# A change to a kernel

A Trainium2 kernel in Tile for eight cores. Each change is traced through the code before it is run; then its result is given, and at the end why.

## The inputs

The reference program's inputs, by name, type and shape, before any split over the cores:

~~~text
x: bfloat16 [128, 64, 128]
ctx_1024: bfloat16 [128, 64, 128]
L0_attn_Wq: bfloat16 [128, 1024]
L0_attn_bq: bfloat16 [1024]
L0_attn_Wk: bfloat16 [128, 1024]
L0_attn_bk: bfloat16 [1024]
L0_attn_Wv: bfloat16 [128, 1024]
L0_attn_bv: bfloat16 [1024]
L0_attn_Wproj: bfloat16 [1024, 128]
L0_attn_bproj: bfloat16 [128]
L0_attn_wq_feat: bfloat16 [64, 32]
L0_attn_wk_feat: bfloat16 [64, 32]
L0_xattn_Wq: bfloat16 [128, 128]
L0_xattn_bq: bfloat16 [128]
L0_xattn_Wk: bfloat16 [128, 128]
L0_xattn_bk: bfloat16 [128]
L0_xattn_Wv: bfloat16 [128, 128]
L0_xattn_bv: bfloat16 [128]
L0_xattn_Wo: bfloat16 [128, 128]
L0_xattn_bo: bfloat16 [128]
L0_ffn_W_fc: bfloat16 [512, 128]
L0_ffn_ln_w: bfloat16 [512]
L0_ffn_ln_b: bfloat16 [512]
L0_ffn_W_proj: bfloat16 [128, 512]
~~~

## The kernel

This version passes the check below.

~~~python
from functools import cache
import ml_dtypes
import numpy as np
from concourse import mybir
from concourse.libnrt import (PhysicalAddress, get_dma_mask_from_physical, logical_to_physical_core_id)
F32 = mybir.dt.float32
BF = mybir.dt.bfloat16
ACT = mybir.ActivationFunctionType
ALU = mybir.AluOpType
AX = mybir.AxisListType
_C = ("core_a", "core_b", "hbm")
def input_shard_spec():
    return {"x": (_C, None, None), "ctx_1024": (_C, None, None)}
@cache
def _routes():
    res = []
    for par in (0, 1):
        phys = [logical_to_physical_core_id(lg, par, trn_type="TRN2") for lg in range(128)]
        m = {}
        for lg, ph in enumerate(phys):
            c = lg - lg % 8
            tot = sum(bin(get_dma_mask_from_physical(phys[c + r], phys[c])).count("1") for r in range(1, 8))
            m[ph] = (lg % 8, PhysicalAddress.from_phys(phys[c]), get_dma_mask_from_physical(ph, phys[c]), tot)
        res.append(m)
    return res
def _tables():
    p = np.arange(128)
    cols = {}
    cols["idn"] = np.eye(128)
    cols["cen"] = np.eye(128) - 1.0 / 128
    cols["par2"] = (p[:, None] // 64 == np.arange(2)[None])
    cols["jh"] = (p[:, None] // 8 % 4 == np.arange(4)[None])
    cols["jm"] = -1.0 * (p[:, None] % 4 == np.arange(4)[None])
    cols["tm"] = -1e-6 * (p[:, None] // 16 == np.arange(4)[None])
    cols["mh"] = -0.5 * np.ones((128, 4))
    g = np.arange(16)
    cols["hm"] = ((np.arange(4)[:, None] == g[None] // 4)[None] & (p[:, None, None] // 32 == g[None, None] % 4)).reshape(128, 64)
    c = np.arange(8)
    cols["vm"] = (g[None, None] == (2 * c[None, :] + p[:, None] // 64)[:, :, None]).reshape(128, 128)
    cols["hb"] = (p[:, None] // 8 == g[None])
    cols["hh"] = (p[:, None] // 8 == p[None] // 8)
    cols["sel"] = (p[:, None, None] % 32 == (2 * np.arange(2)[:, None] + np.arange(128)[None] // 64)[None]).reshape(128, 256)
    off, o = {}, 0
    for k, v in cols.items():
        off[k] = (o, o + v.shape[1])
        o += v.shape[1]
    tab = np.concatenate([v.astype(np.float32) for v in cols.values()], axis=1).astype(ml_dtypes.bfloat16)
    return tab, off
def kernel(tc, ins, outs):
    nc = tc.nc
    out = outs[0]
    NOSYNC = mybir.DependencyInfo(mybir.DependencyClass.NoSync, mybir.DependencyReason.DATA)
    V, S, P, T = nc.vector, nc.scalar, nc.gpsimd, nc.tensor
    from contextlib import ExitStack
    with ExitStack() as st:
        cst = st.enter_context(tc.sbuf_pool(name="cst", bufs=1))
        big = st.enter_context(tc.sbuf_pool(name="big", bufs=1))
        hp = st.enter_context(tc.sbuf_pool(name="hp", bufs=2))
        up = st.enter_context(tc.sbuf_pool(name="up", bufs=4))
        psp = [st.enter_context(tc.psum_pool(name=f"psp{i}", bufs=n)) for i, n in enumerate((3, 3, 2))]
        cur = [0]
        chain = {}
        def ps(shape=(128, 512), dt=F32, pool=None):
            return psp[cur[0] if pool is None else pool].tile(list(shape), dt, tag="ps", name="ps")
        def dep(a, b):
            tc.add_manual_dep(a, b.name, NOSYNC, reason="order")
        def mm(key, o, l, r, start=True, stop=True, chk=False):
            i = T.matmul(o, lhsT=l, rhs=r, start=start, stop=stop, skip_group_check=chk)
            i = i.ins
            if key is not None:
                k = id(key)
                if k in chain:
                    dep(i, chain[k][1])
                chain[k] = (key, i)
            return i
        def tr(o, i, idn):
            return T.transpose(o, i, idn)
        blk = tc.block(name="main", schedule_with_timeline_sim=True)
        blk.__enter__()
        S.preload_act_table_set("natural_log_exp_and_others")
        xin = ins["x"][:, :, :].rearrange("b s d -> (b s) d")
        cin = ins["ctx_1024"][:, :, :].rearrange("b s d -> (b s) d")
        x_nat = big.tile([128, 8, 128], BF, name="x_nat")
        c_nat = big.tile([128, 8, 128], BF, name="c_nat")
        wk_n = big.tile([128, 1024], BF, name="wk_n")
        wq_n = big.tile([128, 1024], BF, name="wq_n")
        wv_n = big.tile([128, 1024], BF, name="wv_n")
        wp_n = big.tile([128, 8, 128], BF, name="wp_n")
        rows = cst.tile([64, 128], BF, name="rows")
        rows2 = cst.tile([64, 128], BF, name="rows2")
        wf = cst.tile([128, 2, 32], BF, name="wf")
        xw = big.tile([128, 4, 128], BF, name="xw")
        wfc = big.tile([128, 4, 128], BF, name="wfc")
        wpr = big.tile([128, 512], BF, name="wpr")
        tab_np, off = _tables()
        NT = tab_np.shape[1]
        tab_d = nc.inline_tensor(tab_np, name="tab_d")
        tab = cst.tile([128, NT], BF, name="tab")
        cut = off["hh"][0]
        xv = xin.rearrange("(t p) d -> p t d", p=128)
        R_BQ, R_BK, R_XQ, R_XK, R_BV, R_BP, R_XV, R_XO, R_LW, R_LB, NR = 0, 8, 16, 17, 18, 26, 27, 28, 29, 33, 37
        P.memset(rows[:], 0.0)
        P.memset(rows2[:], 0.0)
        def rowload(eng, nm, r0, n):
            eng.dma_start(out=(rows if r0 < R_BV else rows2)[r0:r0 + n, :], in_=ins[nm][:].rearrange("(r f) -> r f", r=n))
        nc.sync.dma_start(out=wk_n[:], in_=ins["L0_attn_Wk"][:, :])
        nc.scalar.dma_start(out=tab[:, 0:cut], in_=tab_d[:, 0:cut])
        for qi, nm in ((1, "L0_attn_wk_feat"), (0, "L0_attn_wq_feat")):
            for j in range(2):
                P.dma_start(out=wf[64 * j:64 * j + 64, qi, :], in_=ins[nm][:, :])
        nc.sync.dma_start(out=x_nat[:], in_=xv)
        nc.scalar.dma_start(out=wq_n[:], in_=ins["L0_attn_Wq"][:, :])
        nc.sync.dma_start(out=c_nat[:], in_=cin.rearrange("(t p) d -> p t d", p=128))
        rowload(nc.scalar, "L0_attn_bq", R_BQ, 8)
        rowload(nc.scalar, "L0_attn_bk", R_BK, 8)
        for i, nm in enumerate(("L0_xattn_Wq", "L0_xattn_Wk", "L0_xattn_Wv", "L0_xattn_Wo")):
            nc.sync.dma_start(out=xw[:, i, :], in_=ins[nm][:, :])
        rowload(nc.scalar, "L0_xattn_bq", R_XQ, 1)
        rowload(nc.scalar, "L0_xattn_bk", R_XK, 1)
        nc.sync.dma_start(out=tab[:, cut:NT], in_=tab_d[:, cut:NT])
        nc.sync.dma_start(out=wv_n[:], in_=ins["L0_attn_Wv"][:, :])
        nc.sync.dma_start(out=wp_n[:], in_=ins["L0_attn_Wproj"][:, :].rearrange("(c p) d -> p c d", p=128))
        rowload(nc.sync, "L0_attn_bv", R_BV, 8)
        rowload(nc.sync, "L0_attn_bproj", R_BP, 1)
        rowload(nc.sync, "L0_xattn_bv", R_XV, 1)
        rowload(nc.sync, "L0_xattn_bo", R_XO, 1)
        nc.sync.dma_start(out=wfc[:], in_=ins["L0_ffn_W_fc"][:, :].rearrange("(c p) d -> p c d", p=128))
        nc.sync.dma_start(out=wpr[:], in_=ins["L0_ffn_W_proj"][:, :])
        rowload(nc.sync, "L0_ffn_ln_w", R_LW, 4)
        rowload(nc.sync, "L0_ffn_ln_b", R_LB, 4)
        def tb(nm):
            return tab[:, off[nm][0]:off[nm][1]]
        E = cst.tile([64, 4, 4, 128], BF, name="E")
        P.tensor_copy(out=E[:].rearrange("k t g (j f) -> k (t g j) f", f=32),
                      in_=tab[0:64, 0:64].unsqueeze(2).to_broadcast([64, 64, 32]))
        idn, cen, par2 = tb("idn"), tb("cen"), tb("par2")
        hm = tb("hm").rearrange("p (g h) -> p g h", g=4)
        vm, hb, hh = tb("vm").rearrange("p (c h) -> p c h", c=8), tb("hb"), tb("hh")
        sel = tb("sel").rearrange("p (a m) -> p a m", a=2)
        f0, f1 = off["jh"][0], off["mh"][1]
        tabf = cst.tile([128, f1 - f0], F32, name="tabf")
        V.tensor_copy(out=tabf[:], in_=tab[:, f0:f1])
        jh, jm, tm, mhalf = (tabf[:, off[k][0] - f0:off[k][1] - f0] for k in ("jh", "jm", "tm", "mh"))
        EB = cst.tile([128, 4, 128], BF, name="EB")
        P.memset(EB[:], 0.0)
        BO = cst.tile([128, 128], BF, name="BO")
        P.memset(BO[:], 0.0)
        L0 = cst.tile([128, 128], BF, name="L0")
        P.memset(L0[:], 0.0)
        P.memset(L0[0:1, :], 1.0)
        bvbd = big.tile([128, 8, 65], BF, name="bvbd")
        onesc = cst.tile([128, 128], BF, name="onesc")
        P.memset(onesc[:], -1.0)
        ones32 = cst.tile([128, 128], F32, name="ones32")
        P.memset(ones32[:], 1.0)
        RT, mx = [], []
        for H in range(2):
            r_ = cst.tile([128, 128], BF, name=f"RT{H}")
            P.memset(r_[64:128, :], 1.0)
            RT.append(r_)
            m_ = cst.tile([128, 4, 4, 32], BF, name=f"mx{H}")
            P.memset(m_[:], 0.0)
            mx.append(m_)
        vaug = big.tile([128, 16, 8, 9], BF, name="vaug")
        P.memset(vaug[:], 1.0)
        wc = big.tile([128, 4, 130], BF, name="wc")
        P.memset(wc[:], 1.0)
        PARTS = [(0, 0, 4), (1, 0, 2), (1, 2, 2)]
        z3s = {}
        for k, n in (((0, 0), 4), ((1, 0), 2), ((1, 2), 2)):
            z3s[k] = big.tile([128, n, 129], F32, name=f"z3_{k[0]}{k[1]}")
            P.memset(z3s[k][:, :, 128:129], 128e-5 ** 0.5)
        epsc = cst.tile([128, 1], F32, name="epsc")
        P.memset(epsc[:], 1e-5)
        every = [big.tile([128, 7, 128 * n], BF, name=f"every{i}") for i, (_, _, n) in enumerate(PARTS)]
        dni, ksi = [], []
        late, lastpow = [None], [None]
        def evac(o, i, on):
            i = (S.copy if on == "S" else V.tensor_copy)(out=o, in_=i)
            if on == "V":
                late[0] = i.ins
        def trans8(src_of, n=8):
            p = ps((128, n, 128), BF)
            for i in range(n):
                tr(p[:, i, :], src_of(i), idn)
            return p
        xT = big.tile([128, 1024], BF, name="xT")
        wT = {}
        def wtrans(nm, wn):
            p = trans8(lambda i: wn[:, 128 * i:128 * i + 128])
            w = big.tile([128, 8, 128], BF, name="wT" + nm)
            (S.copy if nm == "v" else V.tensor_copy)(out=w[:], in_=p[:])
            wT[nm] = w
        def xtrans(H):
            p = trans8(lambda i: x_nat[:, 4 * H + i, :], 4)
            (V.tensor_copy if H else S.copy)(out=xT[:].rearrange("d (t p) -> d t p", t=8)[:, 4 * H:4 * H + 4], in_=p[:])
        wkf = big.tile([128, 512], BF, name="wkf")
        wqf = big.tile([128, 512], BF, name="wqf")
        def fold(nm, qi, dst):
            for j in range(2):
                p = ps((128, 8, 32))
                sl = slice(64 * j, 64 * j + 64)
                for c in range(8):
                    mm(None, p[:, c, :], wT[nm][sl, c, :], wf[sl, qi, :])
                (V.tensor_copy if j else S.copy)(out=dst[:].rearrange("d (c j f) -> d j c f", c=8, j=2)[:, j], in_=p[:])
        cols = cst.tile([128, 64], F32, name="cols")
        colb = cst.tile([128, 64], BF, name="colb")
        bqk = cst.tile([128, 4], F32, name="bqk")
        bqi = []
        cq = cst.tile([128, 64], BF, name="cq")
        xqk = cst.tile([128, 2], F32, name="xqk")
        def rowcols():
            p = ps((128, 64), BF)
            tr(p[:], rows[:], idn[0:64, 0:64])
            V.tensor_copy(out=xqk[:], in_=p[:, R_XQ:R_XK + 1])
            V.tensor_copy(out=cq[:], in_=p[:])
        def qkbias():
            p = ps()
            for c in range(8):
                for j in range(2):
                    i = 2 * (c % 2) + j
                    sl = slice(64 * j, 64 * j + 64)
                    o = p[32 * i:32 * i + 32, c // 2:c // 2 + 1]
                    mm(p, o, wf[sl, 0, :], cq[sl, R_BQ + c:R_BQ + c + 1], True, False)
                    mm(p, o, wf[sl, 1, :], cq[sl, R_BK + c:R_BK + c + 1], False, True)
            bqi.append(V.tensor_copy(out=bqk[:], in_=p[:, 0:4]).ins)
        def smallcols():
            p = ps((128, 64), BF)
            tr(p[:], rows2[:], idn[0:64, 0:64])
            V.tensor_copy(out=cols[:], in_=p[:])
            V.tensor_copy(out=colb[:], in_=p[:])
        Mh = big.tile([128, 16, 128], BF, name="Mh")
        bvi = []
        def mprep():
            wpm = cst.tile([128, 8], F32, name="wpm")
            dep(V.tensor_reduce(out=wpm[:], in_=wp_n[:], axis=AX.X, op=ALU.add).ins, dni[0])
            P.tensor_scalar(out=wpm[:], in0=wpm[:], scalar1=1.0 / 128, scalar2=None, op0=ALU.mult)
            wp_c = big.tile([128, 8, 128], BF, name="wp_c")
            bvi.append(P.tensor_tensor(out=wp_c[:], in0=wp_n[:], in1=wpm[:].unsqueeze(2).to_broadcast([128, 8, 128]),
                                          op=ALU.subtract).ins)
            return wp_c
        def mprep2(wp_c):
            for j in range(2):
                for hf in range(2):
                    p = ps((128, 4, 128))
                    for i in range(4):
                        c = 4 * hf + i
                        mm(None, p[:, i, :], wT["v"][64 * j:64 * j + 64, c, :], wp_c[64 * j:64 * j + 64, c, :])
                    dst = Mh[:].rearrange("d (c j) o -> d j c o", j=2)[:, j, 4 * hf:4 * hf + 4, :]
                    (V.tensor_copy if hf else S.copy)(out=dst, in_=p[:])
        def bprep(wp_c):
            P.tensor_tensor(out=bvbd[:, :, 0:64].rearrange("p c (t h) -> p c t h", t=4),
                            in0=colb[:, R_BV:R_BV + 8].unsqueeze(2).unsqueeze(3).to_broadcast([128, 8, 4, 16]),
                            in1=vm.unsqueeze(2).to_broadcast([128, 8, 4, 16]), op=ALU.mult)
            P.tensor_copy(out=bvbd[:, :, 64], in_=colb[:, R_BV:R_BV + 8])
            p = ps()
            for c in range(8):
                mm(p, p[0:65, 0:128], bvbd[:, c, :], wp_c[:, c, :], c == 0, c == 7, True)
            mm(p, p[64:65, 0:128], colb[:, R_BP:R_BP + 1], cen, False, True, True)
            V.tensor_tensor(out=EB[0:64], in0=p[0:64, 0:128].unsqueeze(1).to_broadcast([64, 4, 128]),
                            in1=tm[0:64].unsqueeze(2).to_broadcast([64, 4, 128]), op=ALU.mult)
            S.copy(out=EB[64:65], in_=p[64:65, 0:128].unsqueeze(1).to_broadcast([1, 4, 128]))
        xwT = big.tile([128, 4, 128], BF, name="xwT")
        cT = big.tile([128, 1024], BF, name="cT")
        KT = big.tile([128, 16, 64], BF, name="KT")
        Kbd = big.tile([128, 16, 4, 64], BF, name="Kbd")
        WQ, WK, WV, WO = range(4)
        bq_s = cst.tile([128, 1], F32, name="bq_s")
        sm = 8.0 ** -0.5
        def xprep():
            p = trans8(lambda i: xw[:, i, :], 3)
            V.tensor_copy(out=xwT[:, 0:3, :], in_=p[:])
        def xprep_o():
            p = ps()
            mm(None, p[:, 0:128], xw[:, WO, :], cen)
            V.tensor_copy(out=xwT[:, WO, :], in_=p[:, 0:128])
        def cprep():
            p = trans8(lambda i: c_nat[:, i, :])
            V.tensor_copy(out=cT[:].rearrange("d (t p) -> d t p", t=8), in_=p[:])
        def kproj():
            for hf in range(2):
                p = ps()
                mm(None, p[:], xwT[:, WK, :], cT[:, 512 * hf:512 * hf + 512])
                S.activation(out=KT[:, 8 * hf:8 * hf + 8, :].rearrange("p b k -> p (b k)"), in_=p[:], func=ACT.Identity,
                             bias=xqk[:, 1:2], scale=1.0)
        flag = cst.tile([1, 1], mybir.dt.int32, name="flag")
        qb = cst.tile([1, 1], F32, name="qb")
        def gram():
            p = ps()
            mm(None, p[:, 0:128], xwT[:, WQ, :], xwT[:, WQ, :])
            gm = cst.tile([128, 128], F32, name="gm")
            st2 = cst.tile([128, 2], F32, name="st2")
            V.tensor_tensor(out=gm[:], in0=p[:, 0:128], in1=hh, op=ALU.mult)
            V.tensor_reduce(out=st2[:, 0:1], in_=gm[:], axis=AX.X, op=ALU.add, apply_absolute_value=True)
            V.tensor_tensor(out=st2[:, 1:2], in0=xqk[:, 0:1], in1=xqk[:, 0:1], op=ALU.mult)
            st2b = cst.tile([128, 2], BF, name="st2b")
            V.tensor_scalar(out=st2b[:], in0=st2[:], scalar1=1.01, scalar2=None, op0=ALU.mult)
            return st2b
        def gram2(st2b):
            p = ps((128, 2, 128))
            for i in range(2):
                mm(None, p[0:1, i, :], st2b[:, i:i + 1], idn)
            m2 = cst.tile([1, 2], F32, name="mq2")
            V.tensor_reduce(out=m2[:], in_=p[0:1], axis=AX.X, op=ALU.max)
            V.tensor_scalar(out=qb[:], in0=m2[:, 0:1], scalar1=143.0 / 88.0, scalar2=m2[:, 1:2], op0=ALU.mult, op1=ALU.add)
        def scorebound():
            ksq = cst.tile([128, 1024], BF, name="ksq")
            kt = KT[:].rearrange("p b k -> p (b k)")
            for hf in range(2):
                sl = slice(512 * hf, 512 * hf + 512)
                ki = V.tensor_tensor(out=ksq[:, sl], in0=kt[:, sl], in1=kt[:, sl], op=ALU.mult)
            dep(ksi[0], ki.ins)
            p = ps((128, 8, 16))
            for t in range(8):
                mm(None, p[:, t, :], ksq[:, 128 * t:128 * t + 128], hb)
            st1 = cst.tile([128, 1], F32, name="st1")
            st1b = cst.tile([128, 1], BF, name="st1b")
            V.tensor_reduce(out=st1[:], in_=p[:].rearrange("p t h -> p (t h)"), axis=AX.X, op=ALU.max)
            V.tensor_scalar(out=st1b[:], in0=st1[:], scalar1=1.01, scalar2=None, op0=ALU.mult)
            return st1b
        def scorebound2(st1b):
            p = ps()
            mm(None, p[0:1, 0:128], st1b[:], idn)
            m1 = cst.tile([1, 1], F32, name="mk1")
            V.tensor_reduce(out=m1[:], in_=p[0:1, 0:128], axis=AX.X, op=ALU.max)
            (V.tensor_scalar(out=flag[:], in0=m1[:], scalar1=qb[:], scalar2=4900.0 / 11.0, op0=ALU.mult,
                                       op1=ALU.is_le).ins)
        def xprep2():
            P.tensor_scalar(out=bq_s[:], in0=xqk[:, 0:1], scalar1=sm, scalar2=None, op0=ALU.mult)
            for hf in range(2):
                for j in range(4):
                    ki = V.tensor_scalar(out=Kbd[:, 8 * hf:8 * hf + 8, j, :], in0=KT[:, 8 * hf:8 * hf + 8, :],
                                         scalar1=jh[:, j:j + 1], scalar2=None, op0=ALU.mult)
                    dep(ki.ins, late[0])
                p = ps((128, 8, 8, 8))
                for i in range(8):
                    b = 8 * hf + i
                    for jj in range(2):
                        mm(None, p[64 * jj:64 * jj + 64, i], cT[:, 64 * b:64 * b + 64],
                           xwT[:, WV, :].rearrange("c (g j d) -> c j g d", g=8, j=2)[:, jj])
                evac(vaug[:, 8 * hf:8 * hf + 8, :, 0:8], p[:], "VS"[hf])
            p = ps()
            mm(p, p[0:1, 0:128], colb[:, R_XO:R_XO + 1], cen, True, False)
            mm(p, p[0:1, 0:128], colb[:, R_XV:R_XV + 1], xwT[:, WO, :], False, True)
            V.tensor_copy(out=BO[0:1, :], in_=p[0:1, 0:128])
        cb = cst.tile([128, 128], F32, name="cb")
        hmn = cst.tile([128, 128], F32, name="hmn")
        def fprep():
            asum = cst.tile([128, 2], F32, name="asum")
            ai = V.tensor_reduce(out=asum[:, 0:1], in_=wfc[:].rearrange("p c d -> p (c d)"), axis=AX.X, op=ALU.add,
                            apply_absolute_value=True)
            dep(ai.ins, late[0])
            ai = V.tensor_reduce(out=asum[:, 1:2], in_=wpr[:], axis=AX.X, op=ALU.add, apply_absolute_value=True)
            dep(ai.ins, late[0])
            return asum
        def fprep1(asum):
            p = ps()
            mm(None, p[:, 0:2], ones32[:], asum[:])
            thr = cst.tile([128, 2], F32, name="thr")
            nth = cst.tile([128, 2], F32, name="nth")
            V.tensor_scalar(out=thr[:], in0=p[:, 0:2], scalar1=0.5 / 65536, scalar2=0.5e-6, op0=ALU.mult, op1=ALU.add)
            V.tensor_scalar(out=nth[:], in0=thr[:], scalar1=-1.0, scalar2=None, op0=ALU.mult)
            return thr, nth
        def fprep1b(tn):
            thr, nth = tn
            tern = []
            for i, w in ((0, wfc[:].rearrange("p c d -> p (c d)")), (1, wpr[:])):
                a = cst.tile([128, 512], BF, name=f"ta{i}")
                b = cst.tile([128, 512], BF, name=f"tb{i}")
                q = cst.tile([128, 512], BF, name=f"tq{i}")
                V.tensor_scalar(out=a[:], in0=w, scalar1=thr[:, i:i + 1], scalar2=None, op0=ALU.is_gt)
                V.tensor_scalar(out=b[:], in0=w, scalar1=nth[:, i:i + 1], scalar2=None, op0=ALU.is_lt)
                P.tensor_tensor(out=q[:], in0=a[:], in1=b[:], op=ALU.subtract)
                tern.append(q)
            return tern
        wfpT = big.tile([128, 8, 128], BF, name="wfpT")
        wfT, wpT = wfpT[:, 0:4, :].rearrange("d c h -> d (c h)"), wfpT[:, 4:8, :]
        wpc = big.tile([128, 4, 128], BF, name="wpc")
        lnbb = cst.tile([128, 4, 128], BF, name="lnbb")
        def fprep2(tern):
            p = trans8(lambda i: tern[i // 4][:, 128 * (i % 4):128 * (i % 4) + 128])
            p2 = ps()
            for c in range(4):
                mm(None, p2[:, c:c + 1], tern[1][:, 128 * c:128 * c + 128], onesc[:, 0:1])
            return p, p2
        def fprep2b(pp):
            p, p2 = pp
            V.tensor_copy(out=wfpT[:], in_=p[:])
            wbar = cst.tile([128, 4], F32, name="wbar")
            V.tensor_scalar(out=wbar[:], in0=p2[:, 0:4], scalar1=1.0 / 128, scalar2=None, op0=ALU.mult)
            bc = [128, 4, 128]
            P.tensor_tensor(out=wpc[:], in0=wpT, in1=wbar[:].unsqueeze(2).to_broadcast(bc), op=ALU.add)
            P.tensor_tensor(out=wc[:, :, 0:128], in0=wpc[:], in1=cols[:, R_LW:R_LW + 4].unsqueeze(2).to_broadcast(bc), op=ALU.mult)
            P.tensor_copy(out=lnbb[:], in_=colb[:, R_LB:R_LB + 4].unsqueeze(2).to_broadcast(bc))
        def fprep3():
            p = ps()
            for c in range(4):
                mm(p, p[:, 0:128], onesc[:], wc[:, c, 0:128], c == 0, c == 3)
            V.tensor_copy(out=hmn[:], in_=p[:, 0:128])
            p = ps()
            for c in range(4):
                mm(p, p[:, 0:128], lnbb[:, c, :], wpc[:, c, :], c == 0, c == 3)
            V.tensor_copy(out=cb[:], in_=p[:, 0:128])
        def rsqrt(v, nm, n=4, eps=None):
            y = hp.tile([128, n], F32, name=f"rs_y{nm}{n}")
            if eps is not None:
                P.tensor_scalar(out=v[:], in0=v[:], scalar1=eps, scalar2=None, op0=ALU.add)
            lastpow[0] = P.tensor_tensor(out=y[:], in0=v[:], in1=mhalf[:, 0:n], op=ALU.pow).ins
            return y
        def lnstat(zs, n):
            ss = hp.tile([128, n], F32, name=f"lss{n}")
            for u in range(n):
                junk = up.tile([128, 129], BF, name="lj3")
                if n == 4:
                    V.scalar_tensor_tensor(out=junk[:], in0=zs[:, u, :], scalar=1.0 / 128, in1=zs[:, u, :], op0=ALU.mult,
                                           op1=ALU.mult, accum_out=ss[:, u:u + 1])
                    continue
                S.activation(out=junk[:], in_=zs[:, u, :], func=ACT.Square, scale=128.0 ** -0.5,
                             accum_out=ss[:, u:u + 1])
            return rsqrt(ss, "l", n)
        def lnmul(zs, rs, dst, n=4):
            n = dst.shape[1]
            V.tensor_tensor(out=dst, in0=zs, in1=rs[:].unsqueeze(2).to_broadcast([128, n, 128]), op=ALU.mult)
        def lnorm(zs, dst, act):
            ss = hp.tile([128, 4], F32, name="lsn")
            for u in range(4):
                junk = up.tile([128, 128], BF, name="lj")
                S.activation(out=junk[:], in_=zs[:, u, :], func=ACT.Square, scale=128.0 ** -0.5, accum_out=ss[:, u:u + 1])
            if act:
                rs = hp.tile([128, 4], F32, name="lrs")
                S.activation(out=rs[:], in_=ss[:], func=ACT.Ln, bias=epsc[:], scale=1.0)
                S.activation(out=rs[:], in_=rs[:], func=ACT.Exp, scale=-0.5)
            else:
                rs = rsqrt(ss, "l", 4, 1e-5)
            lnmul(zs[:], rs, dst)
        kp = big.tile([128, 8, 512], BF, name="kp")
        qp = big.tile([128, 4, 1024], BF, name="qp")
        GT = big.tile([128, 16, 16, 32], BF, name="GT")
        CP = big.tile([128, 16, 4, 128], BF, name="CP")
        x1T, x1s, x2s, qns, QTs, KSs, Rs, xcs, x2Ts, x2cs, gTs, FY, Oss = ([None] * 2 for _ in range(13))
        Sps, zos, sqs, ycs = {}, {}, {}, []
        last_exp = [None]
        def attn_k(H, ts=range(4)):
            for tH in ts:
                t = 4 * H + tH
                p = ps()
                mm(None, p[:], xT[:, 128 * t:128 * t + 128], wkf[:])
                S.activation(out=kp[:, t, :], in_=p[:], func=ACT.Exp)
        def attn_q(H, gs=range(4)):
            T0 = 512 * H
            for g in gs:
                p = ps()
                mm(None, p[:], wqf[:, 128 * g:128 * g + 128], xT[:, T0:T0 + 512])
                S.activation(out=qp[:, g, T0:T0 + 512], in_=p[:], func=ACT.Exp, bias=bqk[:, g:g + 1], scale=1.0)
        def attn_g(H, on, tHs=range(4)):
            for tH in tHs:
                t = 4 * H + tH
                for par in range(2):
                    p = ps()
                    sl = slice(64 * par, 64 * par + 64)
                    mm(None, p[:], x_nat[sl, t, :], kp[sl, t, :])
                    evac(GT[:, 2 * t + par].rearrange("d h f -> d (h f)"), p[:], on[2 * tH + par])
        def attn_ks(H):
            p = ps((128, 8, 4))
            for tH in range(4):
                for g in range(4):
                    mm(None, p[:, 2 * tH:2 * tH + 2, g], kp[:, 4 * H + tH, 128 * g:128 * g + 128], par2)
            KS = hp.tile([128, 8, 4, 16], BF, name="KS")
            ksi.append(V.tensor_tensor(out=KS[:], in0=p[:].unsqueeze(3).to_broadcast([128, 8, 4, 16]),
                                       in1=hm.unsqueeze(1).to_broadcast([128, 8, 4, 16]), op=ALU.mult).ins)
            KSs[H] = KS
        def attn_d(H):
            T0, KS = 512 * H, KSs[H]
            p = ps((128, 4, 16))
            for b in range(8):
                par = b % 2
                for g in range(4):
                    mm(p, p[64 * par:64 * par + 64, b // 2, :], qp[:, g, T0 + 64 * b:T0 + 64 * b + 64], KS[:, b, g, :],
                       g == 0, g == 3)
            dn = hp.tile([128, 64], F32, name="dn")
            (V.tensor_scalar(out=dn[:], in0=p[:].rearrange("p t h -> p (t h)"), scalar1=1e-6, scalar2=None,
                                       op0=ALU.add).ins)
            R = hp.tile([128, 64], BF, name="R")
            with nc.allow_low_precision(reason="bf16 operand"):
                dni.append(V.reciprocal(out=R[:], in_=dn[:]).ins)
            Rs[H] = R
        def attn_rt(H):
            R = Rs[H]
            p = ps((64, 128), BF)
            tr(p[:], R[:], idn)
            (V.tensor_copy if H else S.copy)(out=RT[H][0:64, :], in_=p[:])
        def attn_e(H):
            T0 = 512 * H
            qn = hp.tile([128, 4, 512], BF, name="qn")
            for g in range(4):
                p = ps((128, 4, 128))
                for tH in range(4):
                    mm(None, p[:, tH, :], E[:, tH, g, :], RT[H][0:64, :])
                V.tensor_tensor(out=qn[:, g, :], in0=qp[:, g, T0:T0 + 512], in1=p[:].rearrange("p t k -> p (t k)"),
                                op=ALU.mult)
            qns[H] = qn
        def attn_c(H, on, bs=range(8)):
            for b in bs:
                bb = 8 * H + b
                p = ps((128, 4, 128))
                for g in range(4):
                    for i in range(4):
                        mm(None, p[32 * i:32 * i + 32, g, :], GT[:, bb, 4 * g + i, :], Mh[:, 4 * g + i, :])
                evac(CP[:, bb], p[:], on[b])
        def attn_z1(H):
            zos[H] = z = ps((128, 4, 128))
            for tH in range(4):
                t = 4 * H + tH
                mm(z, z[:, tH, :], xT[:, 128 * t:128 * t + 128], cen, tH == 0, False, True)
                mm(z, z[:, tH, :], RT[H][:], EB[:, tH, :], False, False, True)
        def attn_z(H):
            qn, z = qns[H], zos[H]
            for tH in range(4):
                for g in range(4):
                    for par in range(2):
                        b = 2 * tH + par
                        mm(z, z[64 * par:64 * par + 64, tH, :], qn[:, g, 64 * b:64 * b + 64], CP[:, 8 * H + b, g, :],
                           False, g == 3, True)
            x1 = hp.tile([128, 4, 128], BF, name="x1")
            lnorm(z, x1[:], True)
            x1s[H] = x1
        def attn_t(H):
            x1 = x1s[H]
            p = trans8(lambda i: x1[:, i, :], 4)
            xt = hp.tile([128, 4, 128], BF, name="x1T")
            V.tensor_copy(out=xt[:].rearrange("d u p -> d p u"), in_=p[:].rearrange("d t k -> d (t k)").rearrange("d (p u) -> d p u", u=4))
            x1T[H] = xt
        def xattn_q(H):
            p = ps()
            mm(None, p[:].rearrange("d (p u) -> d p u", u=4), xwT[:, WQ, :], x1T[H][:].rearrange("d u p -> d p u"))
            QT = hp.tile([128, 8, 64], BF, name="QT")
            S.activation(out=QT[:].rearrange("p b q -> p (b q)"), in_=p[:], func=ACT.Identity, bias=bq_s[:], scale=sm)
            QTs[H] = QT
        nmxs = [None, None]
        def xattn_m(H, safe):
            QT = QTs[H]
            if not safe:
                for dp in range(2):
                    for r in range(4):
                        A = ps((128, 2, 4, 64))
                        rs = slice(32 * r, 32 * r + 32)
                        for i in range(2):
                            for par in range(2):
                                b = 4 * dp + 2 * i + par
                                mm(None, A[64 * par:64 * par + 64, i].rearrange("p j k -> p (j k)"), QT[rs, b, :],
                                   Kbd[rs, 8 * H + b].rearrange("p j k -> p (j k)"))
                        V.tensor_reduce(out=mx[H][:, 2 * dp:2 * dp + 2, r, 0:4], in_=A[:], axis=AX.X, op=ALU.max)
                p = trans8(lambda i: mx[H][:, i].rearrange("p r j -> p (r j)"), 4)
                nmx = hp.tile([128, 512], BF, name="nmx")
                V.tensor_scalar(out=nmx[:], in0=p[:].rearrange("m t q -> m (t q)"), scalar1=-1.0, scalar2=None, op0=ALU.mult)
                nmxs[H] = nmx
        def xattn_s(H, rp, safe):
                QT, nmx = QTs[H], nmxs[H]
                Sp = [ps((128, 8, 64)), ps((128, 8, 64))]
                prs = [(r, rp % 2) for r in (2 * (rp // 2), 2 * (rp // 2) + 1)]
                if not safe:
                    for Si, (r, jp) in zip(Sp, prs):
                        rs = slice(32 * r, 32 * r + 32)
                        mm(Si, Si[:].rearrange("p b q -> p (b q)"), sel[rs, jp, :], nmx[rs, :], True, False, True)
                for b in range(8):
                    for Si, (r, jp) in zip(Sp, prs):
                        rs = slice(32 * r, 32 * r + 32)
                        mm(Si, Si[:, b, :], Kbd[rs, 8 * H + b, 2 * jp:2 * jp + 2, :].rearrange("p j k -> p (j k)"),
                           QT[rs, b, :], safe, True, not safe)
                Sps[H, rp] = []
                for Si, (r, jp) in zip(Sp, prs):
                    Pt = up.tile([128, 8, 64], BF, name="Pt")
                    ei = S.activation(out=Pt[:].rearrange("p b q -> p (b q)"), in_=Si[:].rearrange("p b q -> p (b q)"),
                                      func=ACT.Exp)
                    last_exp[0] = ei.ins
                    Sps[H, rp].append((2 * r + jp, Pt))
        def xattn_pv(H, rp):
                if rp == 0:
                    Oss[H] = [ps((128, 4, 8, 9), pool=2), ps((128, 4, 8, 9), pool=2)]
                Os = Oss[H]
                for pr, Pt in Sps[H, rp]:
                    for b in range(8):
                        for jj in range(2):
                            sl = slice(64 * jj, 64 * jj + 64)
                            mm(None, Os[jj][64 * (b % 2):64 * (b % 2) + 64, b // 2, pr, :], Pt[sl, b, :],
                               vaug[sl, 8 * H + b, pr, :])
        def xattn_c(H):
            Os = Oss[H]
            xc = hp.tile([128, 4, 128], BF, name="xc")
            xcs[H] = xc
            for jj in range(2):
                rc = up.tile([128, 4, 8], F32, name="rc")
                V.reciprocal(out=rc[:], in_=Os[jj][:, :, :, 8])
                V.tensor_tensor(out=xc[:].rearrange("p t (g j d) -> p j t g d", g=8, j=2)[:, jj], in0=Os[jj][:, :, :, 0:8],
                                in1=rc[:].unsqueeze(3).to_broadcast([128, 4, 8, 8]), op=ALU.mult)
        def xattn_t(H):
            xc = xcs[H]
            p = trans8(lambda i: xc[:, i, :], 4)
            xcT = hp.tile([128, 4, 128], BF, name="xcT")
            V.tensor_copy(out=xcT[:].rearrange("d u p -> d p u"), in_=p[:].rearrange("d t k -> d (t k)").rearrange("d (p u) -> d p u", u=4))
            xcs[H] = xcT
        def xattn_o1(H):
            zos[H] = z = ps((128, 4, 128))
            for u in range(4):
                mm(z, z[:, u, :], x1T[H][:, u, :], cen, u == 0, False, True)
                mm(z, z[:, u, :], L0[:], BO[:], False, False, True)
        def xattn_o2(H):
            xcT, z = xcs[H], zos[H]
            for u in range(4):
                mm(z, z[:, u, :], xcT[:, u, :], xwT[:, WO, :], False, True, True)
            x2 = hp.tile([128, 4, 128], BF, name="x2")
            lnorm(z, x2[:], H == 0)
            x2s[H] = x2
        def ffn_t(H):
            x2 = x2s[H]
            p = trans8(lambda i: x2[:, i, :], 4)
            x2T = hp.tile([128, 512], BF, name="x2T")
            xi = V.tensor_copy(out=x2T[:].rearrange("d (u p) -> d u p", u=4), in_=p[:])
            while H and ycs:
                dep(ycs.pop(), xi.ins)
            x2Ts[H] = x2T
            gTs[H] = hp.tile([128, 4, 512], BF, name="gT")
        def ffn_c(H):
            x2cs[H] = hp.tile([128, 4, 128], F32, name="x2c")
            i = P.tensor_tensor(out=x2cs[H][:], in0=x2s[H][:], in1=cb[:].unsqueeze(1).to_broadcast([128, 4, 128]), op=ALU.add)
            if H:
                dep(i.ins, lastpow[0])
        def ffn_h(H, cs):
            x2T, gT = x2Ts[H], gTs[H]
            for c in cs:
                p = ps()
                mm(None, p[:], wfT[:, 128 * c:128 * c + 128], x2T[:])
                gi = S.activation(out=gT[:, c, :], in_=p[:], func=ACT.Gelu)
                dep(gi.ins, last_exp[0])
                sqs[H, c] = hp.tile([128, 512], BF, name=f"sq{c}")
                e = ("PPVV", "PVSS")[H][c]
                if e != "S":
                    (V if e == "V" else P).tensor_tensor(out=sqs[H, c][:], in0=gT[:, c, :], in1=gT[:, c, :], op=ALU.mult)
            for c in cs:
                if H and c >= 2:
                    S.activation(out=sqs[H, c][:], in_=gT[:, c, :], func=ACT.Square)
        def ffn_y(H):
            gT = gTs[H]
            Ys = [ps((128, 2, 256)) for _ in range(2)]
            for c in range(4):
                for u in range(4):
                    Y = Ys[u // 2]
                    mm(Y, Y[:, u % 2, 0:129], gT[:, c, 128 * u:128 * u + 128], wc[:, c, 0:129], c == 0 and u % 2 == 0, False, True)
            for c in range(4):
                for u in range(4):
                    Y = Ys[u // 2]
                    mm(Y, Y[:, u % 2, 129:130], sqs[H, c][:, 128 * u:128 * u + 128], wc[:, c, 128:129], False, c == 3, True)
            FY[H] = Ys
        def ffn_z1(H):
            Ys = FY[H]
            ss = hp.tile([128, 4, 2], F32, name="ss")
            for w in range(2):
                V.tensor_scalar(out=ss[:, 2 * w:2 * w + 2, :], in0=Ys[w][:, :, 128:130], scalar1=1.0 / 512, scalar2=None, op0=ALU.mult)
            vv = hp.tile([128, 4], F32, name="vv")
            V.tensor_tensor(out=vv[:], in0=ss[:, :, 0], in1=ss[:, :, 0], op=ALU.mult)
            vi = V.scalar_tensor_tensor(out=vv[:], in0=ss[:, :, 1], scalar=1e-5, in1=vv[:], op0=ALU.add, op1=ALU.subtract)
            rs = rsqrt(vv, "f")
            yc = hp.tile([128, 4, 128], F32, name="yc")
            for u in range(4):
                yi = V.scalar_tensor_tensor(out=yc[:, u, :], in0=hmn[:], scalar=ss[:, u, 0:1], in1=Ys[u // 2][:, u % 2, 0:128],
                                            op0=ALU.mult, op1=ALU.add)
                dep(yi.ins, vi.ins)
                if H == 0 and u:
                    ycs.append(yi.ins)
            return rs, yc
        def ffn_z2(H, us, vy):
            (vv, yc), x2c = vy, x2cs[H]
            n = len(us)
            z3 = z3s[H, us[0]]
            for i, u in enumerate(us):
                V.scalar_tensor_tensor(out=z3[:, i, 0:128], in0=yc[:, u, :], scalar=vv[:, u:u + 1],
                                       in1=x2c[:, u, :], op0=ALU.mult, op1=ALU.add)
            return z3[:, :, 0:128], lnstat(z3, n)
        def ffn_z3(H, u0, zr):
            lnmul(zr[0], zr[1], x3[H, u0][:])
        oview = out[:, :, :].rearrange("b s d -> (b s) d").rearrange("(r h p u) d -> p r h u d", r=8, h=2, u=4)
        def send(cc, i):
            H, u0, n = PARTS[i]
            src = x3[H, u0]
            mine = src[:].rearrange("p u d -> p (u d)")
            for arm in tc.SwitchCoreId([mybir.EngineType.Pool, mybir.EngineType.SP], n=256):
                rank, dst, mask, tot = _routes()[arm.node_id_4 & 1][arm.pa.phys]
                if rank == 0:
                    nc.sync.dma_start(out=oview[:, 0, H, u0:u0 + n], in_=src[:])
                    cc.wait_inc(cc.sems[i], tot, acquire=[every[i][:]])
                    nc.sync.dma_start(out=oview[:, 1:8, H, u0:u0 + n].rearrange("p r u d -> p r (u d)"), in_=every[i][:])
                else:
                    cc.remote_dma(every[i][:, rank - 1], mine, remote_sem=cc.sems[i], local_sem=cc.sems[3], pid=dst.pnc,
                                  routing_id=dst.rid, dma_engine_mask=mask)
                    if i == 2:
                        cc.wait_inc(cc.sems[3], 3 * bin(mask).count("1"), acquire_for_writing=[x[:] for x in x3.values()],
                                    block_collective=True)
        x3 = {(H, u0): big.tile([128, n, 128], BF, name=f"x3_{H}{u0}") for H, u0, n in PARTS}
        A, B, C = 0, 1, 2
        def at(pool, f, *a):
            cur[0] = pool
            return f(*a)
        with tc.manual_schedule(engines={mybir.EngineType.PE}):
            at(A, wtrans, "k", wk_n)
            at(A, fold, "k", 1, wkf)
            at(B, xtrans, 0)
            at(B, wtrans, "q", wq_n)
            at(A, attn_k, 0, (0, 1))
            at(B, fold, "q", 0, wqf)
            at(A, attn_k, 0, (2, 3))
            at(C, rowcols)
            at(C, cprep)
            at(B, qkbias)
            at(A, attn_q, 0, (0,))
            at(C, xprep)
            at(A, attn_q, 0, (1,))
            at(C, kproj)
            at(A, attn_q, 0, (2,))
            st2b = at(B, gram)
            at(A, attn_q, 0, (3,))
            at(A, attn_ks, 0)
            at(B, gram2, st2b)
            st1b = at(C, scorebound)
            at(A, attn_d, 0)
            at(C, scorebound2, st1b)
            at(B, wtrans, "v", wv_n)
            at(C, smallcols)
            at(C, xprep_o)
            wp_c = at(B, mprep)
        blk.__exit__(None, None, None)
        def body(safe, cc):
            with tc.block(name=f"body{int(safe)}", schedule_with_timeline_sim=True):
                cc.rebase()
                with tc.manual_schedule(engines={mybir.EngineType.PE}):
                    at(A, attn_rt, 0)
                    at(A, attn_e, 0)
                    at(A, attn_g, 0, "SSSVSVSV", (0, 1))
                    at(B, mprep2, wp_c)
                    at(A, attn_g, 0, "SSSVSVSV", (2, 3))
                    at(B, xtrans, 1)
                    at(C, bprep, wp_c)
                    at(A, attn_c, 0, "SVSVSVSV")
                    at(A, attn_z1, 0)
                    at(B, attn_k, 1, (0,))
                    at(A, attn_z, 0)
                    at(B, attn_k, 1, (1, 2, 3))
                    asum = fprep()
                    at(C, xprep2)
                    tn = at(C, fprep1, asum)
                    at(B, attn_q, 1, (0, 1, 2))
                    at(A, attn_t, 0)
                    tern = fprep1b(tn)
                    at(B, attn_q, 1, (3,))
                    at(A, xattn_q, 0)
                    at(B, attn_ks, 1)
                    at(B, attn_g, 1, "SVSVVVVV", (0,))
                    at(B, attn_d, 1)
                    pp = at(C, fprep2, tern)
                    at(B, attn_rt, 1)
                    at(A, xattn_m, 0, safe)
                    at(A, xattn_s, 0, 0, safe)
                    at(B, attn_e, 1)
                    fprep2b(pp)
                    at(A, xattn_s, 0, 1, safe)
                    at(C, xattn_pv, 0, 0)
                    at(B, attn_g, 1, "SVVVVVVV", (1,))
                    at(A, xattn_s, 0, 2, safe)
                    at(C, xattn_pv, 0, 1)
                    at(B, attn_g, 1, "SVSVVVVV", (2,))
                    at(A, xattn_s, 0, 3, safe)
                    at(C, xattn_pv, 0, 2)
                    at(B, attn_g, 1, "SVSVVVSV", (3,))
                    at(C, xattn_pv, 0, 3)
                    at(A, xattn_c, 0)
                    at(B, attn_c, 1, "SVSVSVSV")
                    at(B, attn_z1, 1)
                    at(B, attn_z, 1)
                    at(A, xattn_t, 0)
                    at(A, fprep3)
                    at(A, xattn_o1, 0)
                    at(A, xattn_o2, 0)
                    at(B, attn_t, 1)
                    at(B, xattn_q, 1)
                    at(A, xattn_o1, 1)
                    at(A, ffn_t, 0)
                    ffn_c(0)
                    at(B, xattn_m, 1, safe)
                    at(B, xattn_s, 1, 0, safe)
                    at(B, xattn_s, 1, 1, safe)
                    at(C, xattn_pv, 1, 0)
                    at(B, xattn_s, 1, 2, safe)
                    at(C, xattn_pv, 1, 1)
                    at(B, xattn_s, 1, 3, safe)
                    at(C, xattn_pv, 1, 2)
                    at(C, xattn_pv, 1, 3)
                    at(A, ffn_h, 0, (0, 1))
                    at(B, xattn_c, 1)
                    at(B, xattn_t, 1)
                    at(A, ffn_h, 0, (2, 3))
                    at(B, xattn_o2, 1)
                    at(A, ffn_y, 0)
                    v0 = ffn_z1(0)
                    at(B, ffn_t, 1)
                    ffn_c(1)
                    at(B, ffn_h, 1, (0, 1, 2, 3))
                    ffn_z3(0, 0, ffn_z2(0, range(4), v0))
                    at(C, ffn_y, 1)
                    v1 = ffn_z1(1)
            send(cc, 0)
            with tc.block(name=f"tail{int(safe)}", schedule_with_timeline_sim=True):
                z1a = ffn_z2(1, (0, 1), v1)
                ffn_z3(1, 0, z1a)
                z1b = ffn_z2(1, (2, 3), v1)
            send(cc, 1)
            with tc.block(name=f"end{int(safe)}", schedule_with_timeline_sim=True):
                ffn_z3(1, 2, z1b)
            send(cc, 2)
        ok = nc.values_load(flag[0:1, 0:1], min_val=0, max_val=1)
        with tc.collective(replica_groups=[list(range(8))], shared_outs=[e[:] for e in every], sems=4) as cc:
            cc.wait_entry_barrier(synchronizes=[e[:] for e in every])
            with tc.If(ok > 0) as cmp:
                body(True, cc)
            with cmp.Else():
                body(False, cc)
~~~

## The check

Each version is built for the chip and then run in the instruction-level simulator with its race detector on. The run must end, and the outputs must be finite and agree with the reference within bounds. A version can fail by a data race, a semaphore race, a deadlock, NaN or inf, wrong values, a read of memory that it has not written, or a refusal by the build. The simulator fills memory that was never written with NaN and refuses most reads of bytes that still belong to an earlier tile. Tile gives a tile its slot at its first write; tiles of one tag take their slots in the order in which the code first writes them, while other ready work may be reordered; a deadlock over slots is found when the kernel is built. The race detector takes semaphore waits and drains, with what follows from them, as order. Queue order serves between TensorE's matmuls and transposes, except in the row-tile case below; on another engine it does not order a compute instruction's write after an earlier compute instruction's read, whatever the distance. It also counts as data races, when nothing orders them, two engines on one PSUM bank and 32-partition quadrant, reads included; two matmuls from different row tiles of one tiling mode into one bank and quadrant; and two Pool instructions in which different Q7 cores both read or both write the same 16 partitions, the cores being counted from each operand's start partition. A wait on an engine's compute instruction covers its earlier compute instructions. Most reads of SBUF or PSUM bytes last written under another tensor's name are refused, padding included.

## Change 1, to the kernel above

~~~diff
--- before.py
+++ after.py
@@ -173,7 +173,7 @@
         epsc = cst.tile([128, 1], F32, name="epsc")
         P.memset(epsc[:], 1e-5)
         every = [big.tile([128, 7, 128 * n], BF, name=f"every{i}") for i, (_, _, n) in enumerate(PARTS)]
-        dni, ksi = [], []
+        dni, ksi, rti = [], [], []
         late, lastpow = [None], [None]
         def evac(o, i, on):
             i = (S.copy if on == "S" else V.tensor_copy)(out=o, in_=i)
@@ -325,13 +325,14 @@
             V.tensor_reduce(out=m1[:], in_=p[0:1, 0:128], axis=AX.X, op=ALU.max)
             (V.tensor_scalar(out=flag[:], in0=m1[:], scalar1=qb[:], scalar2=4900.0 / 11.0, op0=ALU.mult,
                                        op1=ALU.is_le).ins)
-        def xprep2():
+        def kbd():
             P.tensor_scalar(out=bq_s[:], in0=xqk[:, 0:1], scalar1=sm, scalar2=None, op0=ALU.mult)
             for hf in range(2):
                 for j in range(4):
-                    ki = V.tensor_scalar(out=Kbd[:, 8 * hf:8 * hf + 8, j, :], in0=KT[:, 8 * hf:8 * hf + 8, :],
-                                         scalar1=jh[:, j:j + 1], scalar2=None, op0=ALU.mult)
-                    dep(ki.ins, late[0])
+                    P.tensor_scalar(out=Kbd[:, 8 * hf:8 * hf + 8, j, :], in0=KT[:, 8 * hf:8 * hf + 8, :],
+                                    scalar1=jh[:, j:j + 1], scalar2=None, op0=ALU.mult)
+        def xprep2():
+            for hf in range(2):
                 p = ps((128, 8, 8, 8))
                 for i in range(8):
                     b = 8 * hf + i
@@ -347,11 +348,9 @@
         hmn = cst.tile([128, 128], F32, name="hmn")
         def fprep():
             asum = cst.tile([128, 2], F32, name="asum")
-            ai = V.tensor_reduce(out=asum[:, 0:1], in_=wfc[:].rearrange("p c d -> p (c d)"), axis=AX.X, op=ALU.add,
-                            apply_absolute_value=True)
-            dep(ai.ins, late[0])
-            ai = V.tensor_reduce(out=asum[:, 1:2], in_=wpr[:], axis=AX.X, op=ALU.add, apply_absolute_value=True)
-            dep(ai.ins, late[0])
+            for i, w in ((0, wfc[:].rearrange("p c d -> p (c d)")), (1, wpr[:])):
+                ja = up.tile([128, 512], BF, name="ja")
+                dep(S.activation(out=ja[:], in_=w, func=ACT.Abs, accum_out=asum[:, i:i + 1]).ins, rti[0])
             return asum
         def fprep1(asum):
             p = ps()
@@ -368,8 +367,8 @@
                 a = cst.tile([128, 512], BF, name=f"ta{i}")
                 b = cst.tile([128, 512], BF, name=f"tb{i}")
                 q = cst.tile([128, 512], BF, name=f"tq{i}")
-                V.tensor_scalar(out=a[:], in0=w, scalar1=thr[:, i:i + 1], scalar2=None, op0=ALU.is_gt)
-                V.tensor_scalar(out=b[:], in0=w, scalar1=nth[:, i:i + 1], scalar2=None, op0=ALU.is_lt)
+                P.tensor_scalar(out=a[:], in0=w, scalar1=thr[:, i:i + 1], scalar2=None, op0=ALU.is_gt)
+                P.tensor_scalar(out=b[:], in0=w, scalar1=nth[:, i:i + 1], scalar2=None, op0=ALU.is_lt)
                 P.tensor_tensor(out=q[:], in0=a[:], in1=b[:], op=ALU.subtract)
                 tern.append(q)
             return tern
@@ -488,7 +487,7 @@
             R = Rs[H]
             p = ps((64, 128), BF)
             tr(p[:], R[:], idn)
-            (V.tensor_copy if H else S.copy)(out=RT[H][0:64, :], in_=p[:])
+            rti.append((V.tensor_copy if H else S.copy)(out=RT[H][0:64, :], in_=p[:]).ins)
         def attn_e(H):
             T0 = 512 * H
             qn = hp.tile([128, 4, 512], BF, name="qn")
@@ -726,6 +725,8 @@
             at(B, wtrans, "v", wv_n)
             at(C, smallcols)
             at(C, xprep_o)
+            at(B, xtrans, 1)
+            at(B, attn_k, 1)
             wp_c = at(B, mprep)
         blk.__exit__(None, None, None)
         def body(safe, cc):
@@ -733,46 +734,46 @@
                 cc.rebase()
                 with tc.manual_schedule(engines={mybir.EngineType.PE}):
                     at(A, attn_rt, 0)
+                    asum = fprep()
                     at(A, attn_e, 0)
                     at(A, attn_g, 0, "SSSVSVSV", (0, 1))
                     at(B, mprep2, wp_c)
                     at(A, attn_g, 0, "SSSVSVSV", (2, 3))
-                    at(B, xtrans, 1)
                     at(C, bprep, wp_c)
+                    tn = at(C, fprep1, asum)
+                    kbd()
+                    tern = fprep1b(tn)
                     at(A, attn_c, 0, "SVSVSVSV")
                     at(A, attn_z1, 0)
-                    at(B, attn_k, 1, (0,))
+                    at(B, attn_q, 1, (0, 1))
                     at(A, attn_z, 0)
-                    at(B, attn_k, 1, (1, 2, 3))
-                    asum = fprep()
+                    at(B, attn_q, 1, (2, 3))
+                    at(B, attn_ks, 1)
                     at(C, xprep2)
-                    tn = at(C, fprep1, asum)
-                    at(B, attn_q, 1, (0, 1, 2))
+                    at(B, attn_g, 1, "SVSVVVVV", (0,))
                     at(A, attn_t, 0)
-                    tern = fprep1b(tn)
-                    at(B, attn_q, 1, (3,))
+                    at(B, attn_d, 1)
                     at(A, xattn_q, 0)
-                    at(B, attn_ks, 1)
-                    at(B, attn_g, 1, "SVSVVVVV", (0,))
-                    at(B, attn_d, 1)
+                    at(B, attn_g, 1, "SVSVVVVV", (1,))
                     pp = at(C, fprep2, tern)
                     at(B, attn_rt, 1)
                     at(A, xattn_m, 0, safe)
                     at(A, xattn_s, 0, 0, safe)
                     at(B, attn_e, 1)
                     fprep2b(pp)
+                    at(B, attn_g, 1, "SVSVVVVV", (2,))
                     at(A, xattn_s, 0, 1, safe)
                     at(C, xattn_pv, 0, 0)
-                    at(B, attn_g, 1, "SVVVVVVV", (1,))
+                    at(B, attn_g, 1, "SVSVVVVV", (3,))
                     at(A, xattn_s, 0, 2, safe)
                     at(C, xattn_pv, 0, 1)
-                    at(B, attn_g, 1, "SVSVVVVV", (2,))
+                    at(B, attn_c, 1, "VVVVSVSV", (0, 1))
                     at(A, xattn_s, 0, 3, safe)
                     at(C, xattn_pv, 0, 2)
-                    at(B, attn_g, 1, "SVSVVVSV", (3,))
+                    at(B, attn_c, 1, "VVVVSVSV", (2, 3))
                     at(C, xattn_pv, 0, 3)
                     at(A, xattn_c, 0)
-                    at(B, attn_c, 1, "SVSVSVSV")
+                    at(B, attn_c, 1, "VVVVSVSV", (4, 5, 6, 7))
                     at(B, attn_z1, 1)
                     at(B, attn_z, 1)
                     at(A, xattn_t, 0)
~~~

### Trace

1. The diff, in order.
   - Hunk 1 adds the list `rti`.
   - Hunk 2 splits `xprep2`. `kbd` now makes `bq_s` and the eight `Kbd` blocks on Pool, and `late[0]` deps go.
   - Hunk 3: `fprep` replaces two Vector abs-reduces by two ScalarE `Abs` with `accum_out=asum[:, i:i + 1]`. It adds tag `ja` in `up` and a dep on `rti[0]`.
   - Hunk 4: the threshold compares move to Pool.
   - Hunk 5: `attn_rt` appends its copy to `rti`.
   - Hunk 6: `xtrans(1)` and `attn_k(1)` move into the main block, pool B.
   - Hunk 7 reorders the body: `fprep` second, then `fprep1`, `kbd`, `fprep1b` before `attn_c(0)`. `attn_q(1)`, `attn_ks(1)`, `attn_d(1)`, `attn_g(1)` and `attn_c(1)` come earlier or split, with new evacuation strings.

2. `kbd` on Pool. Operands are `Kbd`, `KT`, `jh` and `bq_s`, `xqk`, all SBUF, so the Pool ban on PSUM is not touched. Shapes: j=0, hf=0 writes `Kbd[:, 0:8, 0, :]`, [128,8,64], from `KT[:, 0:8, :]`, the same shape; j=3, hf=1 writes `Kbd[:, 8:16, 3, :]`. `jh` is an F32 [128,1] column of `tabf`, written by Vector in main. Could two Q7 cores touch one 16-partition group? Every operand starts at partition 0, so core k always serves 16k..16k+15. Closed.

3. Readers of what `kbd` makes. `xattn_q(0)` reads `bq_s`; `xattn_m(0)` and `xattn_s` read `Kbd`. In the body `kbd()` stands before `attn_c(0)`, and `xattn_q(0)` well after, so the tracker sees write before read in each branch. `KT` is written by `kproj` in main under the same name. The lost `late[0]` deps were NoSync priority edges; no data order rode on them.

4. ScalarE `Abs`. `asum` is F32, so the sum is not a low-precision one. `ja` is the bf16 main output, [128,512], matching `wfc` flattened (4x128) and `wpr`. Does the accumulator start clean? `lnstat` and `lnorm` write unseeded `ss` the same way and only those columns are later read, so the form writes its result. The Trainium skill's ScalarE activation page says abs is filler in every set, so the preloaded set serves. The accumulator adds fp32 results, so `thr` differs from before by rounding only. `fprep1` reads columns 0 and 1, both written.

5. Space. `ja` adds 4 x 1024 = 4096 bytes per partition, so the total is needed.
   - `big`: 12288 (six naturals) + 3072 + 1056 (`bvbd`) + 2304 + 1056 (`wc`) + 4192 (`z3`) + 14336 (`every`) + 2048 (`xT`) + 6144 (`wT`) + 4096 (`wkf`, `wqf`) + 4096 (`Mh`) + 2048 (`wp_c`) + 13312 (`xwT`, `cT`, `KT`, `Kbd`) + 3072 + 16384 (`kp`, `qp`) + 32768 (`GT`, `CP`) + 2048 (`x3`) = 124320.
   - `cst`: about 23232, with `E` 4096, `ta`/`tb`/`tq` 6144, `ksq` 2048, `mx` 2048 and `tab` 1760 the large ones.
   - `hp`: 26272 per slot, 52544 for two.
   - `up`: (288 + 256 + 1024 + 128) x 4 = 6784, plus 4096 = 10880.

   The sum is 210976 against about 208 KiB = 212992. It fits, with about 2 KB left.

6. Pool compares. `a`, `b` are SBUF bf16, `w` SBUF bf16, `thr`/`nth` F32 [128,1]: legal memories. `q = a - b` on Pool reads what Pool wrote on the same partitions; each core reads its own share, and Tile tracks the tiles.

7. `dep(..., rti[0])`. In `body(True)`, `attn_rt(0)` has just appended, so `rti[0]` is the ScalarE copy into `RT[0]` and the edge points back in the same block. `body(False)` appends items 2 and 3, yet `fprep` still names item 0, the copy in the If branch. Does that hang? The edge is NoSync and both ends are on ScalarE; it asks for issue order, not a semaphore, and its source was traced and scheduled before the Else was traced. No cycle can form, as nothing in the If waits on the Else. How the builder treats an edge to a finished block is not printed; the lines show no wait made from it.

8. `xtrans(1)` and `attn_k(1)` in main. `xtrans(1)` writes `xT` columns 512..1023 from `x_nat` tiles 4..7, and `attn_k(1)` writes `kp[:, 4:8]`. Both are bufs=1 tiles that neither branch rewrites now, so both branches read the main values. `wkf` is complete after `fold("k")`. Pool B has three slots; each tile here is evacuated by Vector or ScalarE with no further need, so the four trips drain. The readers, `attn_q(1)`, `attn_ks(1)`, `attn_g(1)` and `attn_z1(1)`, come later.

9. Body order, values. `attn_q(1)` all four g precede `attn_d(1)`; `attn_ks(1)` precedes `attn_d(1)`; `attn_d(1)` precedes `attn_rt(1)`, which precedes `attn_e(1)`. `attn_g(1)` covers tH 0, 1, 2, 3, filling `GT` 8..15. `attn_c(1)` at b=0,1 needs `GT[8]`, `GT[9]` (tH 0); at b=6,7 needs `GT[14]`, `GT[15]` (tH 3), written before. Strings have 8 characters; indices reach 7. `Mh` is done by `mprep2`. All 16 `CP` blocks exist before `attn_z(1)`.

10. Slot deadlock. Pool C (2): `bprep`, `fprep1`, three of `xprep2`, then `fprep2`'s pair, then the `Oss` pair. `fprep1`'s matmul waits on `asum`, which needs only DMA data and the `RT[0]` copy, earlier in PE order. The `fprep2` pair waits on `tern`, hence Pool after `thr`, all earlier. `fprep2b` frees both before `xattn_pv(0,0)`, with no C tile between. Pool A: `z` is held from `attn_z1(0)` to `lnorm`; the PE work between is on B only. Pool B: `attn_c(1)` tiles are evacuated singly while `Os` sits in C. No cycle.

11. Row tiles and banks. `attn_g(1)` uses 64-row halves, each par in its own full-bank tile; a reused bank is awaited through its evacuation. `xattn_s` keeps its row groups in separate tiles. Interleaving does not put two row tiles into one live bank.

12. Ranking. No value, order, slot or space fault is met. The riskiest new access is the Else branch's edge to `rti[0]` of the If branch; the NoSync class with both ends on ScalarE closes it as far as printed. Second is the roughly 2 KB of free SBUF. The forecast is a pass.

Verdict before the run: it passes the check (chance of passing: 77 in 100).

### Result

The version deadlocked.

~~~text
concourse.bass_interp.DeadlockException: Deadlock detected!
Core 0, ins I-532, BassTileConditionalBlock from kernel.py::822 deadlocked waiting for instruction I-539, InstTensorCopy from kernel.py::490 to start in instruction I-532
Core 0, ins I-5931, BassTilePoolBoundary (release boundary of pool psp2) from kernel.py::55 deadlocked waiting for instruction I-1929, InstMatmult from kernel.py::68 to complete in instruction I-5931
Core 0, ins I-5931, BassTilePoolBoundary (release boundary of pool psp2) from kernel.py::55 deadlocked waiting for instruction I-1325, InstMatmult from kernel.py::68 to complete in instruction I-5931
Core 0, ins I-5931, BassTilePoolBoundary (release boundary of pool psp2) from kernels/tile_own_8b1e74b
~~~

## Trying a fix

The first line says conditional block I-532 waits for I-539 to start, and that wait sits in I-532 itself. I-539 is the `InstTensorCopy` from line 490, the `rti.append(...)` copy of `attn_rt`. Its number, close above I-532's, makes it likely the first copy traced in the If branch. `rti` is never emptied, so when `body(False, cc)` traces `fprep`, `rti[0]` still names that If copy. The Else edge leaves its arm, and likely counts as an edge of the whole block onto an instruction inside it. NoSync does not remove it. The `psp2` boundary lines (I-1929, I-1325) likely follow; the last is cut. The line at fault is `fprep`'s `dep(..., rti[0])`. A repair can name the copy of its own arm: `rti[-1]`, since `attn_rt(0)` directly precedes `fprep`. `dni[0]` and `ksi[0]` stay within main.

~~~diff
--- before.py
+++ after.py
@@ -351,5 +351,5 @@
             for i, w in ((0, wfc[:].rearrange("p c d -> p (c d)")), (1, wpr[:])):
                 ja = up.tile([128, 512], BF, name="ja")
-                dep(S.activation(out=ja[:], in_=w, func=ACT.Abs, accum_out=asum[:, i:i + 1]).ins, rti[0])
+                dep(S.activation(out=ja[:], in_=w, func=ACT.Abs, accum_out=asum[:, i:i + 1]).ins, rti[-1])
             return asum
         def fprep1(asum):
~~~

At `fprep` the list holds one item in the If arm and three in the Else arm, so `rti[-1]` is each arm's own `attn_rt(0)` copy, on ScalarE and in the same block. The self-wait goes, and the first arm is unchanged. No tile or byte is added. What remains is what the deadlock may have hidden: the narrow SBUF total, a slot cycle in the reordered body, or a race around the operations moved to Pool. None shows in the printed order, so a pass is likely. Chance of passing: 84 in 100.

The patched version passed the check.

The pass confirms that the index was the fault and that no second fault stood behind it for this check. It does not test the reading that the edge counts for the whole block. The patch cures the fault for the check and gives up nothing: each arm's `Abs` stays behind its own `attn_rt(0)` copy. No other printed edge needs mending. The patched version was not run on a chip.

## Why change 1 failed

Tile schedules an If block as one discrete unit, and a NoSync edge emits no semaphore but still constrains the ordering. A manual edge out of the Else branch therefore must not end in the If branch. Before the change `fprep` took `late[0]`, a single cell that `evac` overwrites in each trip of `body`, so each edge stayed in its own branch.

On a chip. The build stops while the instructions are being ordered, so no program exists and nothing reaches a chip.

The trace in hindsight. Step 7 reached the line and counted the list correctly: "`fprep` still names item 0, the copy in the If branch". It then closed the question with "its source was traced and scheduled before the Else was traced" and "No cycle can form". The source was indeed traced first; that it was also scheduled first, and that no cycle could form, were assumed. Scheduling happens after tracing, and If and Else form one conditional, so no finished block lies behind the Else. Step 12 then called this the riskiest access and closed it with "the NoSync class with both ends on ScalarE", which rules out a semaphore wait but not an ordering constraint.

The printed code gave a warning. Its other edges taken from a shared list or cell name something in the same branch or an earlier block: `last_exp[0]` and `lastpow[0]` are overwritten in each trip before use, `ycs` is filled and popped empty in each trip, and `dni[0]` and `ksi[0]` are used in `main`. `rti[0]` alone outlives its branch.

Step 5 also miscounts: `wkf` and `wqf` are [128, 512] BF, 1024 bytes each, so 2048 and not 4096. `big` is 122272, and with the step's other figures the total is 208928, leaving about 4 KB rather than 2.

To carry over. When a change adds a manual dependency taken from a list that a twice-traced body fills, list the items per trip and check that in the Else trip the index does not name an instruction of the If branch; a NoSync edge into the sibling branch can still deadlock the ordering.
